# A change to a kernel

A Trainium2 kernel in raw Bass. Each change is traced through the code before it is run; then its result is given, and at the end why.

## The inputs

From the reference program:

~~~python
kernel_name = 'mk_decoder_preln_d2_seqx_r8_2b75ac'
~~~

The reference program's inputs, by name, type and shape:

~~~text
x: float32 [1, 1024, 128]
ctx_1024: float32 [1, 6404, 128]
L0_attn_Wq: float32 [128, 128]
L0_attn_bq: float32 [128]
L0_attn_Wk: float32 [128, 128]
L0_attn_bk: float32 [128]
L0_attn_Wv: float32 [128, 128]
L0_attn_bv: float32 [128]
L0_attn_Wfb: float32 [256, 128]
L0_attn_bfb: float32 [128]
L0_attn_Wo: float32 [128, 128]
L0_attn_bo: float32 [128]
L0_attn_g1: float32 [128]
L0_attn_b1: float32 [128]
L0_attn_g2: float32 [128]
L0_attn_b2: float32 [128]
L0_xattn_Wq: float32 [128, 128]
L0_xattn_bq: float32 [128]
L0_xattn_Wk: float32 [128, 128]
L0_xattn_bk: float32 [128]
L0_xattn_Wv: float32 [128, 128]
L0_xattn_bv: float32 [128]
L0_xattn_gamma: float32 [128]
L0_xattn_beta: float32 [128]
L0_ffn_w_freq_real: float32 [128, 128]
L0_ffn_w_freq_imag: float32 [128, 128]
L0_ffn_bias: float32 [128]
L1_attn_q_proj: float32 [128, 128]
L1_attn_k_proj: float32 [128, 128]
L1_attn_v_proj: float32 [128, 128]
L1_attn_o_proj: float32 [128, 128]
L1_xattn_W: float32 [128, 128]
L1_xattn_b: float32 [128]
L1_ffn_W1: float32 [8, 128, 512]
L1_ffn_b1: float32 [8, 512]
L1_ffn_W2: float32 [8, 512, 128]
L1_ffn_b2: float32 [8, 128]
L1_ffn_gate_W: float32 [128, 8]
L1_ffn_shared_W: float32 [128, 128]
L1_ffn_shared_b: float32 [128]
L1_ffn_gamma: float32 [128]
L1_ffn_beta: float32 [128]
~~~

## The kernel

This version passes the check below. Parts that the changes do not touch are left out, as marked.

~~~python
from contextlib import ExitStack
import concourse.bass as bass
from concourse import mybir
ALU = mybir.AluOpType
ACT = mybir.ActivationFunctionType
AX = mybir.AxisListType
F32 = mybir.dt.float32
F16 = mybir.dt.float16
BF16 = mybir.dt.bfloat16
P = 128
TOKENS = 1024
TT = TOKENS // P
HALF = 512
HT = HALF // P
# ... lines 15 to 19 left out
HPG = HEADS // GROUPS
STRIP = 32
EXPERTS, HIDDEN = 8, 512
HC = HIDDEN // P
# ... lines 24 to 26 left out
SQ = ["ident", "L0_attn_Wq", "L0_attn_Wk", "L0_attn_Wv", "blocks", "wfb_f", "wfb_r", "L0_attn_Wo", "L0_xattn_Wq",
      "xwk_t", "L0_xattn_Wv", "wr", "wi", "cos", "sin", "nsin", "wqc_t", "wkc_t", "wvc_t", "woc_t", "w1x_t",
      "L1_xattn_W", "L1_ffn_shared_W"]
COLS = ["L0_attn_bq", "L0_attn_bk", "L0_attn_bv", "L0_attn_g1", "L0_attn_b1", "L0_attn_g2", "L0_attn_b2",
        "L0_xattn_bq", "L0_xattn_bk", "L1_xattn_b"]
ROWS = ["L0_attn_bfb", "L0_attn_bo", "L0_xattn_bv", "L0_xattn_gamma", "L0_xattn_beta", "L0_ffn_bias",
        "L1_ffn_shared_b", "L1_ffn_gamma", "L1_ffn_beta"]
WSCALE = 64.0
def decoder_kernel(nc, a, out):
    with ExitStack() as ctx:
        def sb(name, shape, dt=F32):
            return ctx.enter_context(nc.sbuf_tensor(name, shape, dt))
        def sem(name):
            return ctx.enter_context(nc.semaphore(name))
        PS = ctx.enter_context(nc.psum_tensor("PS", [P, 8, HALF], F32))
        X = sb("X", [P, TT, P])
        XN = sb("XN", [P, TT, P])
        XT = sb("XT", [P, TOKENS])
        NAT = sb("NAT", [P, TT, P])
        BIG = sb("BIG", [P, (KT + 1) * HALF])
# ... lines 47 to 52 left out
        RM = sb("RM", [P, 2, HALF])
        LS = sb("LS", [P, 2, HALF])
# ... lines 55 to 66 left out
        SQUARES = sb("SQUARES", [P, len(SQ), P])
        W = {n: SQUARES[:, k, :] for k, n in enumerate(SQ)}
        COLUMNS = sb("COLUMNS", [P, len(COLS)])
        C = {n: COLUMNS[:, k:k + 1] for k, n in enumerate(COLS)}
        ROWS_ALL = sb("ROWS_ALL", [P, len(ROWS), P])
        R = {n: ROWS_ALL[:, k, :] for k, n in enumerate(ROWS)}
# ... lines 73 to 86 left out
        ident = W["ident"]
# ... lines 88 to 94 left out
        def norm_stage(src, dst, eps, scale=1.0, bias=0.0, turn=True, loaded=None, alongside=None):
# ... lines 96 to 124 left out
                def _(pool):
                    for h in range(2):
                        own = slice(h * HT, (h + 1) * HT)
                        pool.wait_ge(s_var, 2 * n + h + 1)
                        pool.tensor_tensor(RS[:, own], VE[:, own], NEGHALF[:, own], ALU.pow).then_inc(s_rstd, 1)
# ... lines 130 to 133 left out
                    def _(pe):
                        for t in range(TT):
                            pe.wait_ge(s_normed, n * TT + t + 1)
                            pe.transpose(PS[:, t // HT, (t % HT) * P:(t % HT + 1) * P], dst[:, t, :],
                                         ident[:, :]).then_inc(s_turned, 1)
                    @block.scalar
                    def _(act):
                        for h in range(2):
                            act.wait_ge(s_turned, turns * TT + (h + 1) * HT)
                            act.activation(XT[:, h * HALF:(h + 1) * HALF], PS[:, h, :], ACT.Identity,
                                           bias=bias, scale=scale).then_inc(s_xt, 1)
        CN = work(0, KT, P)
# ... lines 146 to 149 left out
            def _(sp):
                sp.dma_start(X[:, :, :], a["x"][0].rearrange("(t p) d -> p t d", p=P)).then_inc(s_x, 16)
                sp.dma_start(SQUARES[:, 0:EARLY, :], a["squares"][:, 0:EARLY, :]).then_inc(s_sq, 16)
                sp.dma_start(CN, ctx_main).then_inc(s_ctx, 16)
                sp.dma_start(VTAIL[:, :], ctx_tail).then_inc(s_ctx, 16)
                sp.dma_start(SQUARES[:, EARLY:, :], a["squares"][:, EARLY:, :]).then_inc(s_late, 16)
                sp.dma_start(BF_ALL[:, :, :], a["bf_squares"]).then_inc(s_mask, 16)
            @block.scalar
            def _(act):
                act.dma_start(COLUMNS[:, :], a["columns"]).then_inc(s_vec, 16)
                act.dma_start(ROWS_ALL[:, :, :].rearrange("p k d -> p (k d)"), a["rows"].partition_broadcast(P)
                              ).then_inc(s_vec, 16)
            @block.gpsimd
            def _(pool):
                pool.memset(NEGHALF[:, :], -0.5).then_inc(s_const, 1)
                pool.memset(ONES[:, :], 1.0).then_inc(s_const, 1)
# ... lines 166 to 185 left out
        with nc.Block() as block:
            @block.tensor
            def _(pe):
# ... lines 189 to 203 left out
                for t in range(TT):
# ... lines 205 to 207 left out
                    pe.matmul(o, XT[:, t * P:(t + 1) * P], ident[:, :], start=False, stop=True).then_inc(s_lz, 1)
            @block.gpsimd
            def _(pool):
                for v in (LQ, LK, LV):
                    pool.memset(v[:, 0:2], 0.0).then_inc(s_pad, 1)
                    pool.memset(v[:, PADW - 2:PADW], 0.0).then_inc(s_pad, 1)
            @block.scalar
            def _(act):
                for i, (v, b) in enumerate(((LQ, "L0_attn_bq"), (LK, "L0_attn_bk"), (LV, "L0_attn_bv"))):
                    for h in range(2):
                        act.wait_ge(s_lp, 2 * i + h + 1)
                        act.activation(v[:, 2 + h * HALF:2 + (h + 1) * HALF], PS[:, 2 * i + h, :], ACT.Identity,
                                       bias=C[b][:, 0:1]).then_inc(s_lq, 1)
                for n in range(9):
                    act.wait_ge(s_lsc, n + 1)
                    act.activation(PR[:, n // 3, (n % 3) * CW:(n % 3 + 1) * CW], PS[:, n % 6, 0:CW],
                                   ACT.Copy).then_inc(s_lev, 1)
                for j in range(3):
                    act.wait_ge(s_lch, 3 + j)
                    act.activation(PR[:, j, :], PR[:, j, :], ACT.Exp, scale=float(HD) ** -0.5).then_inc(s_lexp, 1)
            @block.vector
            def _(dve):
                dve.wait_ge(s_lq, 4)
                dve.wait_ge(s_pad, 4)
                for j in range(3):
                    dve.tensor_tensor(PR[:, j, :], LQ[:, 1:PADW - 1], LK[:, j:j + TOKENS + 2],
                                      ALU.mult).then_inc(s_prod, 1)
# ... lines 235 to 243 left out
                dve.tensor_tensor(LM, PR[:, 0, :], PR[:, 1, :], ALU.add).then_inc(s_lch, 1)
                dve.wait_ge(s_lch, 6)
                dve.tensor_tensor(LM, LM, PR[:, 2, :], ALU.add).then_inc(s_lch, 1)
# ... lines 247 to 250 left out
                for j in range(3):
                    dve.tensor_tensor(PR[:, j, :], PR[:, j, :], LV[:, j:j + TOKENS + 2], ALU.mult).then_inc(s_lch, 1)
                dve.wait_ge(s_lch, 10)
                dve.tensor_tensor(LA, PR[:, 0, :], PR[:, 1, :], ALU.add).then_inc(s_lch, 1)
                dve.wait_ge(s_lch, 12)
                dve.tensor_tensor(LA, LA, PR[:, 2, :], ALU.add).then_inc(s_lch, 1)
                dve.wait_ge(s_lch, 13)
                dve.tensor_tensor(LA, LA, LM, ALU.mult).then_inc(s_la, 1)
                for h in range(2):
                    dve.wait_ge(s_lz, (h + 1) * HT)
                    dve.tensor_tensor(NAT[:, h * HT:(h + 1) * HT, :],
                                      PS[:, h, :].rearrange("p (t d) -> p t d", d=P),
                                      R["L0_attn_bfb"][:, :].unsqueeze(1).broadcast_to([P, HT, P]),
                                      ALU.add).then_inc(s_lzc, 1)
        norm_stage(NAT, NAT, 1e-6, scale=C["L0_attn_g2"][:, 0:1], bias=C["L0_attn_b2"][:, 0:1], alongside=late_loads)
        lin = {"n": 0}
        s_lin, s_linb, s_ling, s_linx, s_lwait = (sem(n) for n in ("linear_done", "linear_biased", "linear_gelu", "linear_added", "linear_weights"))
        def linear_stage(weight, bias_row, gelu, meanwhile=None):
# ... lines 269 to 272 left out
            with nc.Block() as block:
# ... lines 274 to 276 left out
                def _(pe):
                    for t in range(TT):
                        pe.matmul(PS[:, t // HT, (t % HT) * P:(t % HT + 1) * P], XT[:, t * P:(t + 1) * P],
                                  weight, start=True, stop=True).then_inc(s_lin, 1)
                @block.vector
                def _(dve):
                    for h in range(2):
                        dve.wait_ge(s_lin, n * TT + (h + 1) * HT)
                        dve.tensor_tensor(NAT[:, h * HT:(h + 1) * HT, :],
                                          PS[:, h, :].rearrange("p (t d) -> p t d", d=P),
                                          bias_row.unsqueeze(1).broadcast_to([P, HT, P]),
                                          ALU.add).then_inc(s_linb, 1)
                    for h in range(2):
# ... lines 290 to 294 left out
                        dve.tensor_tensor(v, v, NAT[:, h * HT:(h + 1) * HT, :], ALU.add).then_inc(s_linx, 1)
                if gelu:
                    @block.scalar
                    def _(act):
                        for h in range(2):
                            act.wait_ge(s_linb, 2 * n + h + 1)
                            v = NAT[:, h * HT:(h + 1) * HT, :]
                            act.activation(v, v, ACT.Gelu).then_inc(s_ling, 1)
        linear_stage(W["L0_attn_Wo"][:, :], R["L0_attn_bo"][:, :], True)
        LOTS = (KT + 3) // 4
        with nc.Block() as block:
            @block.tensor
            def _(pe):
                pe.wait_ge(s_ctx, 32)
                for b in range(LOTS):
                    if b >= 4:
                        pe.wait_ge(s_ctx_lo, b - 3)
                    for t in range(4 * b, min(4 * b + 4, KT)):
                        mm = pe.transpose(PS[:, b % 4, (t % 4) * P:(t % 4 + 1) * P], CN[:, t, :], ident[:, :])
                    mm.then_inc(s_ctx_turned, 1)
                pe.transpose(PS[:, 4, 0:TAIL], VTAIL[:, :], ident[0:TAIL, 0:TAIL]).then_inc(s_ctx_turned, 1)
# ... lines 316 to 321 left out
            def _(act):
                for b in range(LOTS + 1):
                    src, cols = part(b)
                    act.wait_ge(s_ctx_turned, b + 1)
                    act.activation(CTH[:, cols], src, ACT.Copy).then_inc(s_ctx_hi, 1)
            @block.vector
            def _(dve):
                for b in range(LOTS + 1):
                    src, cols = part(b)
                    dve.wait_ge(s_ctx_hi, b + 1)
                    dve.tensor_tensor(CTL[:, cols], src, CTH[:, cols], ALU.subtract).then_inc(s_ctx_lo, 1)
        s_q, s_qs, s_qf, s_qh, s_ql, s_cb, s_cbs = (sem(n) for n in (
            "cross_q", "cross_q_biased", "cross_q_folded", "cross_q_high", "cross_q_low", "cross_key_bias", "cross_key_bias_kept"))
        s_sc, s_scc, s_mx, s_mxf, s_mt, s_mr, s_dg, s_mb = (sem(n) for n in (
            "cross_scores", "cross_scores_copied", "cross_max", "cross_max_joined", "cross_max_turned",
            "cross_max_rows", "cross_max_diagonal", "cross_max_spread"))
        s_sub, s_pr, s_pv, s_sv, s_sp, s_ot = (sem(n) for n in (
            "cross_shifted", "cross_probs", "cross_values", "cross_sum_vector", "cross_sum_pool", "cross_out_turned"))
        s_va, s_vb = sem("values_in_a"), sem("values_in_b")
        s_l, s_rl, s_on, s_of = sem("cross_sums"), sem("cross_sum_recip"), sem("cross_out"), sem("cross_finished")
        QF = work(KT * HALF - TOKENS, TOKENS)
        CB = sb("CB", [P, TT])
        xc = {"n": 0}
        def query_stage(w_query, query_bias, w_fold, key_bias):
            n = xc["n"]
            with nc.Block() as block:
                @block.tensor
                def _(pe):
                    for h in range(2):
                        pe.matmul(PS[:, h, :], w_query, XT[:, h * HALF:(h + 1) * HALF], start=True,
                                  stop=True).then_inc(s_q, 1)
                    for h in range(2):
                        pe.wait_ge(s_qs, 2 * n + h + 1)
                        pe.matmul(PS[:, 2 + h, :], w_fold, QF[:, h * HALF:(h + 1) * HALF], start=True,
                                  stop=True).then_inc(s_qf, 1)
                    for t in range(TT):
                        mm = pe.matmul(PS[:, 4, t:t + 1], QF[:, t * P:(t + 1) * P], key_bias, start=True, stop=True)
                    mm.then_inc(s_cb, 1)
                @block.scalar
                def _(act):
                    for h in range(2):
                        act.wait_ge(s_q, 2 * n + h + 1)
                        act.activation(QF[:, h * HALF:(h + 1) * HALF], PS[:, h, :], ACT.Identity,
                                       bias=query_bias).then_inc(s_qs, 1)
                    for h in range(2):
                        act.wait_ge(s_qf, 2 * n + h + 1)
                        act.activation(QH[:, h * HALF:(h + 1) * HALF], PS[:, 2 + h, :], ACT.Copy).then_inc(s_qh, 1)
                @block.vector
                def _(dve):
                    for h in range(2):
                        dve.wait_ge(s_qh, 2 * n + h + 1)
                        dve.tensor_tensor(QL[:, h * HALF:(h + 1) * HALF], PS[:, 2 + h, :],
                                          QH[:, h * HALF:(h + 1) * HALF], ALU.subtract).then_inc(s_ql, 1)
                    dve.wait_ge(s_cb, n + 1)
                    dve.tensor_copy(CB[:, :], PS[:, 4, 0:TT]).then_inc(s_cbs, 1)
# ... lines 377 to 383 left out
        def attend_stage(values_of, scores_of):
# ... lines 385 to 406 left out
            with nc.Block() as block:
# ... lines 408 to 423 left out
                def _(pe):
# ... lines 425 to 452 left out
                    if v is not None:
# ... lines 454 to 460 left out
                        for k in range(HT):
                            for e in summed:
                                mm = pe.matmul(PS[:, 7, v * HT + k:v * HT + k + 1], LS[:, e, k * P:(k + 1) * P],
                                               ONES[:, 0:1], start=(e == summed[0]), stop=(e == 1))
                        mm.then_inc(s_l, 1)
                    if s is not None:
# ... lines 467 to 470 left out
                        for k in range(HT):
                            mm = pe.transpose(PS[:, 7, k * P:(k + 1) * P], RM[:, 0, k * P:(k + 1) * P], ident[:, :])
                        mm.then_inc(s_mt, 1)
# ... lines 474 to 477 left out
                def _(act):
# ... lines 479 to 499 left out
                    if s is not None:
                        for u in range(copy_lag):
                            keep(STEPS, u - copy_lag)
                        if v is not None:
# ... lines 504 to 511 left out
                def _(dve):
# ... lines 513 to 515 left out
                    def add(i, u, first):
# ... lines 517 to 519 left out
                        if first and k == 0:
                            dve.tensor_copy(LS[:, 0, :], slot(j)).then_inc(s_sv, 1)
                        else:
                            dve.wait_ge(s_sv, dbase + i * len(dsums) + k)
                            dve.tensor_tensor(LS[:, 0, :], slot(j), LS[:, 0, :], ALU.add).then_inc(s_sv, 1)
                    def maximum(i, u, first):
# ... lines 526 to 528 left out
                        if first and u < 2:
# ... lines 530 to 533 left out
                    def part(i, u, first):
                        if v is not None:
                            shift(i, u)
                            if u - 2 in dsums:
                                add(i, u - 2, first)
                            if u == STEP - 1:
                                for w in dsums:
                                    if w + 2 >= STEP:
                                        add(i, w, first)
                        if s is not None and not (first and u < max_lag):
                            maximum(i, u - max_lag, first)
                    in_steps(dve, part)
                    if v is not None:
                        dve.tensor_tensor(tail_slot, tail_slot, PS[0:TAIL, 6, :], ALU.subtract).then_inc(s_sub, 1)
                    if s is not None:
# ... lines 549 to 555 left out
                    if v is not None:
                        dve.wait_ge(s_l, nv + 1)
                        dve.reciprocal(RL[:, v * HT:(v + 1) * HT], PS[:, 7, v * HT:(v + 1) * HT]).then_inc(s_rl, 1)
                        if s is None:
                            keep_mix(dve)
                    if s is not None:
                        dve.wait_ge(s_mt, ns + 1)
                        dve.tensor_reduce(MX[:, :], PS[:, 7, :].rearrange("p (k q) -> p k q", q=P), AX.X,
# ... lines 564 to 566 left out
                        dve.tensor_tensor(MC[:, :], MX[:, :], cb, ALU.add).then_inc(s_mr, 1)
# ... lines 568 to 570 left out
                        for k in range(HT):
                            dve.tensor_scalar(DG[:, k, :], ident[:, :], MX[:, k:k + 1], None,
                                              ALU.mult).then_inc(s_dg, 1)
                        if v is not None:
                            keep_mix(dve)
                if v is not None:
                    @block.gpsimd
                    def _(pool):
                        def part(i, u, first):
# ... lines 580 to 584 left out
                            if first and k == 0:
                                pool.tensor_copy(LS[:, 1, :], slot(j)).then_inc(s_sp, 1)
                            else:
                                pool.wait_ge(s_sp, pbase + i * len(psums) + k)
                                pool.tensor_tensor(LS[:, 1, :], slot(j), LS[:, 1, :], ALU.add).then_inc(s_sp, 1)
                        in_steps(pool, part)
                        pool.wait_ge(s_pr, vbase + TILES)
                        pool.wait_ge(s_sp, pbase + STEPS * len(psums))
                        l = LS[0:TAIL, 1, :]
                        pool.tensor_tensor(l, tail_slot, l, ALU.add).then_inc(s_sp, 1)
        def attend():
# ... lines 596 to 606 stand in the diff
                        pe.matmul(PS[:, t // HT, (t % HT) * P:(t % HT + 1) * P], OT[:, t * P:(t + 1) * P],
                                  w_value, start=True, stop=True).then_inc(s_on, 1)
                @block.vector
                def _(dve):
                    for t in range(TT):
                        dve.wait_ge(s_on, n * TT + (t // HT + 1) * HT)
                        dve.tensor_scalar(NAT[:, t, :], PS[:, t // HT, (t % HT) * P:(t % HT + 1) * P],
                                          RL[:, t:t + 1], None, ALU.mult).then_inc(s_of, 1)
            xc["n"] += 1
# ... lines 616 to 623 left out
        KS = work16(8192, PAIRS_ALL, TOKENS)
        VA = work(12288, TT, HEADS, STRIP)
# ... lines 626 to 629 left out
        AT = [AT3[:, g, :] for g in range(GROUPS - 1)] + [OT[:, :]]
# ... lines 631 to 637 left out
        s_cq0, s_ck1, s_cv0 = (sem(n) for n in ("causal_q_cleared", "causal_k_ones", "causal_v_set"))
# ... lines 639 to 647 left out
        norm_stage(X, XN, 1e-5)
        query_stage(W["L0_xattn_Wq"][:, :], C["L0_xattn_bq"][:, 0:1], W["xwk_t"][:, :], C["L0_xattn_bk"][:, 0:1])
        attend()
        mix_stage(W["L0_xattn_Wv"][:, :], ones_in_values)
        s_ew = sem("elementwise_chain")
        ew = {"n": 0}
        def elementwise_stage(ops):
            with nc.Block() as block:
                @block.vector
                def _(dve):
                    for o, i0, i1, op in ops:
                        if ew["n"]:
                            dve.wait_ge(s_ew, ew["n"])
                        dve.tensor_tensor(o, i0, i1, op).then_inc(s_ew, 1)
                        ew["n"] += 1
        def over_tokens(row):
            return row[:, :].unsqueeze(1).broadcast_to([P, TT, P])
        N3, X3, XN3 = NAT[:, :, :], X[:, :, :], XN[:, :, :]
        elementwise_stage([(N3, N3, over_tokens(R["L0_xattn_bv"]), ALU.add), (N3, N3, XN3, ALU.add)])
        norm_stage(NAT, NAT, 1e-5, turn=False)
        elementwise_stage([(N3, N3, over_tokens(R["L0_xattn_gamma"]), ALU.mult),
                           (N3, N3, over_tokens(R["L0_xattn_beta"]), ALU.add), (X3, X3, N3, ALU.add)])
        s_fa, s_fac, s_fm, s_fmc = (sem(n) for n in ("mix_parts", "mix_parts_copied", "mix_matrix", "mix_matrix_copied"))
        with nc.Block() as block:
            block.gpsimd(clear_queries)
            @block.tensor
            def _(pe):
                pe.matmul(PS[:, 0, 0:P], W["wr"][:, :], W["cos"][:, :], start=True, stop=False)
                pe.matmul(PS[:, 0, 0:P], W["wi"][:, :], W["sin"][:, :], start=False, stop=True).then_inc(s_fa, 1)
                pe.matmul(PS[:, 1, 0:P], W["wi"][:, :], W["cos"][:, :], start=True, stop=False)
                pe.matmul(PS[:, 1, 0:P], W["wr"][:, :], W["nsin"][:, :], start=False, stop=True).then_inc(s_fa, 1)
                pe.wait_ge(s_fac, 2)
                pe.matmul(PS[:, 2, 0:P], AMT[:, 0, :], W["cos"][:, :], start=True, stop=False)
                pe.matmul(PS[:, 2, 0:P], AMT[:, 1, :], W["nsin"][:, :], start=False, stop=True).then_inc(s_fm, 1)
            @block.scalar
            def _(act):
                for k in range(2):
                    act.wait_ge(s_fa, k + 1)
                    act.activation(AMT[:, k, :], PS[:, k, 0:P], ACT.Copy).then_inc(s_fac, 1)
                act.wait_ge(s_fm, 1)
                act.activation(MIX[:, :], PS[:, 2, 0:P], ACT.Copy, scale=1.0 / P).then_inc(s_fmc, 1)
        norm_stage(X, XN, 1e-5)
        linear_stage(MIX[:, :], R["L0_ffn_bias"][:, :], False, lambda pool: ones_in_keys(pool, 0))
        norm_stage(X, XN, 1e-5)
        s_cp, s_ch, s_cr1, s_cm, s_cl, s_cv, s_cst, s_cst2 = (sem(n) for n in (
            "causal_projected", "causal_high", "causal_rest", "causal_middle", "causal_low", "causal_values",
            "causal_stacked", "causal_keys_high_stacked"))
        with nc.Block() as block:
# ... lines 696 to 709 left out
            def _(pool):
                ones_in_keys(pool, 1)
                stack(pool, KS, KP, 1, (0, 2, 4), ((s_ch, 4),), s_cst2)
            @block.tensor
            def _(pe):
                for u in range(4):
                    w = W["wqc_t"] if u < 2 else W["wkc_t"]
                    pe.matmul(PS[:, u, :], w[:, :], XT[:, (u % 2) * HALF:(u % 2 + 1) * HALF], start=True,
                              stop=True).then_inc(s_cp, 1)
                for t in range(TT):
                    pe.matmul(PS[:, 4 + t // HT, (t % HT) * P:(t % HT + 1) * P], XT[:, t * P:(t + 1) * P],
                              W["wvc_t"][:, :], start=True, stop=True).then_inc(s_cp, 1)
# ... lines 722 to 725 left out
            def _(act):
                for u in range(4):
                    act.wait_ge(s_cp, u + 1)
                    act.activation(parts(u)[0], PS[:, u, :], ACT.Copy).then_inc(s_ch, 1)
                for u in range(4):
                    act.wait_ge(s_cr1, u + 1)
                    act.activation(parts(u)[1], RST[:, u % 2, :], ACT.Copy).then_inc(s_cm, 1)
                stack(act, KS, KP, 1, (1, 5, 3), ((s_ch, 4), (s_cm, 4), (s_cl, 4)), s_cst)
# ... lines 734 to 758 left out
            def _(sp):
                stack(sp, QS, QP, 0, (0, 1, 3, 2, 5, 4), ((s_ch, 2), (s_cm, 2), (s_cl, 2)), s_cst)
        s_c1, s_c1m, s_c1j, s_c1k, s_c1n, s_c1q = (sem(n) for n in (
            "causal_rows", "causal_rows_used", "causal_row_max_joined", "causal_max_rest", "causal_max_part",
            "causal_q_with_max"))
        s_c2, s_c2e, s_c2v, s_c2a = (sem(n) for n in ("causal_scores", "causal_probs", "causal_mixed", "causal_mix_kept"))
        SHORT_AT_END = 2
        LOT = ([(g, 0) for g in range(GROUPS - SHORT_AT_END)] + [(g, 1) for g in range(GROUPS)]
# ... lines 767 to 782 left out
        def columns(h, k):
            first = max(0, k * P - h * HALF)
# ... lines 785 to 814 left out
        with nc.Block() as block:
            @block.tensor
            def _(pe):
                def pass1(j):
# ... lines 819 to 821 left out
                    if item[0] == "turn":
                        pe.wait_ge(s_c1n, 3 * (item[1] + 1))
                        for t in range(HT):
                            mm = pe.matmul(PS[0:3 * HPG, b, t * P:(t + 1) * P],
                                           MXP[:, t, :, :].rearrange("p i k -> p (i k)"), IDB[:, :],
                                           start=True, stop=True)
                        mm.then_inc(s_c1, 1)
# ... lines 829 to 837 left out
                def scores(n, pair):
                    lot, k = STEPS2[n]
                    g, h = LOT[lot]
                    first, width = columns(h, k)
# ... lines 842 to 849 left out
                    for a in range(2):
                        mm = pe.matmul(PS[:, b + a, 0:width], KS[:, 2 * g + pair, k * P:(k + 1) * P],
                                       QS[:, g * HPG + 2 * pair + a, h * HALF + first:(h + 1) * HALF],
                                       start=not diagonal, stop=True, skip_group_check=True)
                    mm.then_inc(s_c2, 1)
                def values(n):
                    lot, k = STEPS2[n]
                    g, h = LOT[lot]
                    first, width = columns(h, k)
# ... lines 859 to 861 left out
                    for i in range(HPG):
                        mm = pe.matmul(PS[STRIP * i:STRIP * (i + 1), 6, first:HALF], VA[:, k, g * HPG + i, :],
                                       PB[:, n % 3, i, 0:width], start=(k == 0),
                                       stop=(k == (h + 1) * HT - 1), skip_group_check=True)
                    mm.then_inc(s_c2v, 1)
# ... lines 867 to 886 left out
            def _(act):
# ... lines 888 to 891 left out
                for n in range(N2):
                    lot, k = STEPS2[n]
                    first, width = columns(LOT[lot][1], k)
# ... lines 895 to 905 left out
            def _(dve):
# ... lines 907 to 912 left out
                for j, item in enumerate(ITEMS):
# ... lines 914 to 923 left out
                    dve.tensor_reduce(MXC[:, lot, t % HT, i:i + 1, c], PS[:, BANK[j], 0:row_width(t, c)], AX.X,
                                      ALU.max).then_inc(s_c1m, 1)
            @block.gpsimd
            def _(pool):
                for lot, (g, h) in enumerate(LOT):
# ... lines 929 to 935 left out
                    pool.tensor_scalar(MXN[:, :, :], maxima, -1.0, None, ALU.mult).then_inc(s_c1k, 1)
# ... lines 937 to 951 left out
            def _(sp):
                for lot, (g, h) in enumerate(LOT):
                    sp.wait_ge(s_c1m, ITEMS.index(("turn", lot)) + 1)
                    if lot >= 1:
                        sp.wait_ge(s_c1q, 16 * HPG * lot)
                    for i in range(HPG):
                        row = HROWS * (i % 2) + MAXROW
                        sp.dma_start(QS[row:row + 3, g * HPG + i, h * HALF:(h + 1) * HALF],
                                     MP[3 * i:3 * (i + 1), :]).then_inc(s_c1q, 16)
        s_ct1, s_cr, s_ca, s_ct2, s_ca2, s_co, s_cx = (sem(n) for n in (
# ... lines 962 to 966 left out
        with nc.Block() as block:
            @block.tensor
            def _(pe):
                for t in range(TT):
                    if t >= 4:
                        pe.wait_ge(s_ca, t - 3)
                    for g in range(GROUPS):
                        mm = pe.transpose(PS[:, t % 4, g * P:(g + 1) * P], AT[g][:, t * P:(t + 1) * P], ident[:, :])
                    mm.then_inc(s_ct1, 1)
                for t in range(TT):
                    pe.wait_ge(s_ca, t + 1)
                    pe.transpose(PS[:, 4 + t // HT, (t % HT) * P:(t % HT + 1) * P], AN[:, t, :],
                                 ident[:, :]).then_inc(s_ct2, 1)
                for t in range(TT):
                    pe.wait_ge(s_ca2, t // HT + 1)
                    pe.matmul(PS[:, 6 + t // HT, (t % HT) * P:(t % HT + 1) * P], ANT[:, t * P:(t + 1) * P],
                              W["woc_t"][:, :], start=True, stop=True).then_inc(s_co, 1)
            @block.scalar
            def _(act):
                for h in range(2):
                    act.wait_ge(s_ct2, (h + 1) * HT)
                    act.activation(ANT[:, h * HALF:(h + 1) * HALF], PS[:, 4 + h, :], ACT.Copy).then_inc(s_ca2, 1)
            @block.vector
            def _(dve):
                for t in range(TT):
                    src = PS[:, t % 4, :].rearrange("p (h s) -> p h s", s=STRIP)
                    dve.wait_ge(s_ct1, t + 1)
                    dve.reciprocal(RN[:, t, :], src[:, :, HD]).then_inc(s_cr, 1)
                    dve.wait_ge(s_cr, t + 1)
                    dve.tensor_tensor(AN[:, t, :].rearrange("p (h d) -> p h d", d=HD), src[:, :, 0:HD],
                                      RN[:, t, :].unsqueeze(2).broadcast_to([P, HEADS, HD]),
                                      ALU.mult).then_inc(s_ca, 1)
                for h in range(2):
# ... lines 1000 to 1011 stand in the diff
        B1 = work(7168, EXPERTS * HC)
        B1S = work(7208, 2, HC)
        B2 = work(7232, P)
        GW = work(7360, EXPERTS)
        LG = work(7424, TT, EXPERTS)
        G1 = work(7488, TT, EXPERTS, EXPERTS)
        G2 = work(8000, TT, EXPERTS, EXPERTS)
        LOW = work(8512, EXPERTS, EXPERTS)
        RK = work(8576, TT, EXPERTS)
        S8 = work(8640, TT)
        CMB = work(8704, TT, EXPERTS)
        CMT = work(8768, TOKENS)
# ... lines 1024 to 1028 left out
        s_wa, s_wb, s_ws, s_wh, s_wl, s_xh, s_xl = (sem(n) for n in (
# ... lines 1030 to 1032 left out
        def load_expert(sp, e, k):
            s = s_wa if k == 0 else s_wb
            sp.dma_start(RAW[:, k, 0, :], a["L1_ffn_W1"][bass.ds(e, 1), :, :].rearrange("e d h -> d (e h)")
                         ).then_inc(s, 16)
            sp.dma_start(RAW[:, k, 1, :].rearrange("p (c d) -> p c d", d=P),
                         a["L1_ffn_W2"][bass.ds(e, 1), :, :].rearrange("e (c p) d -> p (e c) d", p=P)
                         ).then_inc(s, 16)
        def split_expert(pool, i, k):
            e = i * 2 + k
            def by(k):
                return FACTORS[:, k:k + 1].unsqueeze(2).broadcast_to([P, 2, HIDDEN])
            raw, high, low = RAW[:, k, :, :], WH[:, k, :, :], WL[:, k, :, :]
            pool.wait_ge(s_wa if k == 0 else s_wb, 32 * i + 32)
            pool.tensor_tensor(raw, raw, by(1), ALU.mult).then_inc(s_ws, 1)
            pool.wait_ge(s_ws, e + 1)
# ... lines 1048 to 1074 stand in the diff
                for t in range(TT):
                    mm = pe.matmul(PS[:, 0, t * EXPERTS:(t + 1) * EXPERTS], XT[:, t * P:(t + 1) * P], GW,
                                   start=True, stop=True)
                mm.then_inc(s_gl, 1)
                for t in range(TT):
# ... lines 1080 to 1095 stand in the diff
                def chained(instruction):
                    instruction.then_inc(s_gc, 1)
                    steps[0] += 1
                def across(v):
                    return v.unsqueeze(2).broadcast_to([P, TT, EXPERTS])
                for h in range(2):
                    half = slice(h * HALF, (h + 1) * HALF)
                    dve.wait_ge(s_xh, h + 1)
                    dve.tensor_tensor(XL[:, half], XT[:, half], XH[:, half], ALU.subtract).then_inc(s_xl, 1)
                dve.wait_ge(s_gl, 1)
                dve.tensor_reduce(S8, PS[:, 0, 0:TT * EXPERTS].rearrange("p (t e) -> p t e", e=EXPERTS), AX.X,
                                  ALU.max).then_inc(s_gc, 1)
# ... lines 1108 to 1113 stand in the diff
                dve.reciprocal(S8, S8).then_inc(s_gc, 1)
                dve.wait_ge(s_gc, 4)
                dve.tensor_tensor(LG, LG, across(S8), ALU.mult).then_inc(s_gc, 1)
                dve.wait_ge(s_gc, 5)
                mine = LG.unsqueeze(3).broadcast_to([P, TT, EXPERTS, EXPERTS])
                other = LG.unsqueeze(2).broadcast_to([P, TT, EXPERTS, EXPERTS])
                dve.tensor_tensor(G1, other, mine, ALU.is_gt).then_inc(s_gc, 1)
                dve.tensor_tensor(G2, other, mine, ALU.is_equal).then_inc(s_gc, 1)
                dve.wait_ge(s_gc, 7)
                dve.wait_ge(s_gw, 48)
                dve.tensor_tensor(G2, G2, LOW.unsqueeze(1).broadcast_to([P, TT, EXPERTS, EXPERTS]),
                                  ALU.mult).then_inc(s_gc, 1)
                dve.wait_ge(s_gc, 8)
                dve.tensor_tensor(G1, G1, G2, ALU.add).then_inc(s_gc, 1)
                dve.wait_ge(s_gc, 9)
                dve.tensor_reduce(RK, G1, AX.X, ALU.add).then_inc(s_gc, 1)
                dve.wait_ge(s_gc, 10)
                dve.scalar_tensor_tensor(out=CMB, in0=RK, scalar=1.5, in1=LG, op0=ALU.is_lt,
                                         op1=ALU.mult).then_inc(s_gc, 1)
                dve.wait_ge(s_gc, 11)
                dve.tensor_reduce(S8, CMB, AX.X, ALU.add).then_inc(s_gc, 1)
                dve.wait_ge(s_gc, 12)
# ... lines 1136 to 1156 stand in the diff
                    half = slice(h * HALF, (h + 1) * HALF)
# ... lines 1158 to 1167 stand in the diff
            @block.sync
            def _(sp):
                with sp.Fori(1, PAIRS) as i:
                    for k in range(2):
                        sp.wait_ge(s_wl, i * 2 + k - 1)
# ... lines 1173 to 1178 stand in the diff
                        split_expert(pool, i, k)
            @block.tensor
            def _(pe):
                def product(o, high, low, rhs_high, rhs_low, start, stop):
                    pe.matmul(o, high, rhs_high, start=start, stop=False)
                    pe.matmul(o, high, rhs_low, start=False, stop=False)
                    return pe.matmul(o, low, rhs_high, start=False, stop=stop)
                def hidden(i, k, first):
                    slot, h = k // 2, k % 2
# ... lines 1188 to 1190 left out
                    for c in range(HC):
                        if not (first and k == 0):
                            pe.wait_ge(s_hh, (i * UPP + k - 1) * HC + c + 1)
                        cols = slice(c * P, (c + 1) * P)
                        product(PS[:, c, :], WH[:, slot, 0, cols], WL[:, slot, 0, cols], XH[:, half], XL[:, half],
                                True, True).then_inc(s_h, 1)
                def output(i, k, early):
                    slot, h = k // 2, k % 2
                    pe.wait_ge(s_hl, (i * UPP + k + 1) * HC)
                    if not early:
                        pe.wait_ge(s_acc, (i * UPP + k - 1) * HT)
                    for t in range(HT):
                        for c in range(HC):
                            cols, mine = slice(c * P, (c + 1) * P), slice(t * P, (t + 1) * P)
# ... lines 1205 to 1213 stand in the diff
                            output(i - 1, UPP - 1, False)
                step(0, True)
                with pe.Fori(1, PAIRS) as i:
                    step(i, False)
                output(PAIRS - 1, UPP - 1, False)
            @block.scalar
            def _(act):
                def step(i, first):
                    for k in range(UPP):
                        slot, h = k // 2, k % 2
                        if h == 0:
                            act.activation(B1S[:, slot, :], B1[:, bass.ds(i * (2 * HC) + slot * HC, HC)],
                                           ACT.Copy).then_inc(s_bc, 1)
                            act.wait_ge(s_bc, i * 2 + slot + 1)
                        if not (first and k < 2):
                            act.wait_ge(s_y, (i * UPP + k - 1) * HT)
                        for c in range(HC):
                            act.wait_ge(s_h, (i * UPP + k) * HC + c + 1)
                            bias = B1S[:, slot, c:c + 1]
                            act.activation(HID[:, h, c, :], PS[:, c, :], ACT.Gelu, bias=bias,
# ... lines 1234 to 1244 stand in the diff
                        dve.wait_ge(s_hh, (i * UPP + k) * HC + c + 1)
                        dve.tensor_tensor(HL[:, h, c, :], HID[:, h, c, :], HH[:, h, c, :],
                                          ALU.subtract).then_inc(s_hl, 1)
                def accumulate(i, k):
                    slot, h = k // 2, k % 2
                    dve.wait_ge(s_y, (i * UPP + k + 1) * HT)
                    for t in range(HT):
                        v = ACC[:, h * HT + t, :]
                        dve.scalar_tensor_tensor(out=v, in0=PS[:, 4 + k % 2, t * P:(t + 1) * P],
                                                 scalar=CMB[:, h * HT + t, bass.ds(i * 2 + slot, 1)], in1=v,
                                                 op0=ALU.mult, op1=ALU.add).then_inc(s_acc, 1)
# ... lines 1256 to 1265 stand in the diff
                accumulate(PAIRS - 1, UPP - 1)
        norm_stage(ACC, NAT, 1e-5, turn=False)
        elementwise_stage([(N3, N3, over_tokens(R["L1_ffn_gamma"]), ALU.mult),
                           (N3, N3, over_tokens(R["L1_ffn_beta"]), ALU.add), (X3, X3, N3, ALU.add)])
        with nc.Block() as block:
            @block.sync
            def _(sp):
                sp.dma_start(out[0].rearrange("(t p) d -> p t d", p=P), X[:, :, :]).then_inc(s_out, 16)
                sp.wait_ge(s_out, 16)
def kernel(**inputs):
# ... lines 1276 to 1282 left out
    f["w1x_t"] = f["L1_xattn_W"].T
# ... lines 1284 to 1287 left out
    f["b1_cols"] = f["L1_ffn_b1"].reshape(EXPERTS * HC, P).T
    k = np.arange(P)
    turn = 2.0 * np.pi * (np.outer(k, k) % P) / P
    f["ident"] = np.eye(P, dtype=np.float32)
# ... lines 1292 to 1302 left out
    e = np.arange(EXPERTS)
    f["lower"] = (e[None, :] < e[:, None]).astype(np.float32).reshape(-1)
    used = ("x", "ctx_1024", "squares", "bf_squares", "columns", "rows", "lower", "b1_cols", "L1_ffn_b2", "L1_ffn_gate_W",
# ... lines 1306 to 1316 left out
~~~

## The check

Each version is built for the chip and then run in the instruction-level simulator with its race detector on. The run must end, and the outputs must be finite and agree with the reference within bounds. A version can fail by a data race, a semaphore race, a deadlock, NaN or inf, wrong values, a read of memory that it has not written, or a refusal by the build. The simulator fills memory that was never written with NaN and refuses most reads of bytes that still belong to an earlier tile. The race detector takes semaphore waits and drains, with what follows from them, as order. Queue order serves between TensorE's matmuls and transposes, except in the row-tile case below; on another engine it does not order a compute instruction's write after an earlier compute instruction's read, whatever the distance. It also counts as data races, when nothing orders them, two engines on one PSUM bank and 32-partition quadrant, reads included; two matmuls from different row tiles of one tiling mode into one bank and quadrant; and two Pool instructions in which different Q7 cores both read or both write the same 16 partitions, the cores being counted from each operand's start partition. A wait on an engine's compute instruction covers its earlier compute instructions. Most reads of SBUF or PSUM bytes last written under another tensor's name are refused, padding included.

## Change 1, to the kernel above

~~~diff
--- before.py
+++ after.py
@@ -596,11 +596,13 @@
             attend_stage(None, 0)
             attend_stage(0, 1)
             attend_stage(1, None)
-        def mix_stage(w_value, meanwhile=None):
+        def mix_stage(w_value, meanwhile=None, loads=None):
             n = xc["n"]
             with nc.Block() as block:
                 if meanwhile is not None:
                     block.gpsimd(meanwhile)
+                if loads is not None:
+                    block.sync(loads)
                 @block.tensor
                 def _(pe):
                     for t in range(TT):
@@ -1000,12 +1002,6 @@
                     dve.wait_ge(s_co, (h + 1) * HT)
                     v = X[:, h * HT:(h + 1) * HT, :]
                     dve.tensor_tensor(v, PS[:, 6 + h, :].rearrange("p (t d) -> p t d", d=P), v, ALU.add).then_inc(s_cx, 1)
-        norm_stage(X, XN, 1e-5)
-        query_stage(W["w1x_t"][:, :], C["L1_xattn_b"][:, 0:1], W["L1_xattn_W"][:, :], C["L1_xattn_b"][:, 0:1])
-        attend()
-        mix_stage(ident[:, :])
-        elementwise_stage([(X3, X3, N3, ALU.add)])
-        norm_stage(X, XN, 1e-5)
         ACC = work(0, TT, P)
         HID = work(1024, 2, HC, HALF)
         RAW = work(5120, 2, 2, HIDDEN)
@@ -1048,27 +1044,29 @@
             pool.tensor_tensor(high, raw, by(0), ALU.mult).then_inc(s_wh, 1)
             pool.wait_ge(s_wh, e + 1)
             pool.tensor_tensor(low, raw, high, ALU.subtract).then_inc(s_wl, 1)
-        s_fs, s_gw, s_b1, s_gl, s_gc, s_ge, s_ct, s_ctc, s_sg, s_b2 = (sem(n) for n in (
-            "factors_set", "gate_loaded", "hidden_biases_loaded", "gate_logits", "gate_chain", "gate_exp", "combine_turned", "combine_kept",
+        s_fs, s_sb, s_gw, s_b1, s_gl, s_gc, s_ge, s_ct, s_ctc, s_sg, s_b2 = (sem(n) for n in (
+            "factors_set", "shared_biased", "gate_loaded", "hidden_biases_loaded", "gate_logits", "gate_chain", "gate_exp", "combine_turned", "combine_kept",
             "shared_gelu", "bias_mixed"))
+        def load_gate_and_first(sp):
+            sp.dma_start(GW, a["L1_ffn_gate_W"]).then_inc(s_gw, 16)
+            sp.dma_start(LOW.rearrange("p a b -> p (a b)"), a["lower"].partition_broadcast(P)).then_inc(s_gw, 16)
+            sp.dma_start(B2[0:EXPERTS, :], a["L1_ffn_b2"]).then_inc(s_gw, 16)
+            load_expert(sp, 0, 0)
+            sp.dma_start(B1, a["b1_cols"]).then_inc(s_b1, 16)
+            load_expert(sp, 1, 1)
+        norm_stage(X, XN, 1e-5)
+        query_stage(W["w1x_t"][:, :], C["L1_xattn_b"][:, 0:1], W["L1_xattn_W"][:, :], C["L1_xattn_b"][:, 0:1])
+        attend()
+        mix_stage(ident[:, :], loads=load_gate_and_first)
+        elementwise_stage([(X3, X3, N3, ALU.add)])
+        norm_stage(X, XN, 1e-5)
         with nc.Block() as block:
-            @block.sync
-            def _(sp):
-                sp.dma_start(B2[0:EXPERTS, :], a["L1_ffn_b2"]).then_inc(s_gw, 16)
-                sp.dma_start(GW, a["L1_ffn_gate_W"]).then_inc(s_gw, 16)
-                sp.dma_start(LOW.rearrange("p a b -> p (a b)"), a["lower"].partition_broadcast(P)).then_inc(s_gw, 16)
-                load_expert(sp, 0, 0)
-                load_expert(sp, 1, 1)
-                sp.dma_start(B1, a["b1_cols"]).then_inc(s_b1, 16)
-                sp.wait_ge(s_gw, 48)
-                sp.wait_ge(s_b1, 16)
             @block.gpsimd
             def _(pool):
                 pool.memset(FACTORS[:, 0:1], 1.0).then_inc(s_fs, 1)
                 pool.memset(FACTORS[:, 1:2], WSCALE).then_inc(s_fs, 1)
                 pool.wait_ge(s_fs, 2)
                 split_expert(pool, 0, 0)
-                split_expert(pool, 0, 1)
             @block.tensor
             def _(pe):
                 pe.wait_ge(s_gw, 48)
@@ -1080,16 +1078,6 @@
                     mm = pe.matmul(PS[:, 1 + t // HT, (t % HT) * P:(t % HT + 1) * P], XT[:, t * P:(t + 1) * P],
                                    W["L1_ffn_shared_W"][:, :], start=True, stop=True)
                 mm.then_inc(s_gl, 1)
-                pe.wait_ge(s_gc, 14)
-                for t in range(TT):
-                    mm = pe.transpose(PS[0:EXPERTS, 3 + t // HT, (t % HT) * P:(t % HT + 1) * P], CMB[:, t, :],
-                                      ident[:, :])
-                mm.then_inc(s_ct, 1)
-                pe.wait_ge(s_ctc, 1)
-                for t in range(TT):
-                    mm = pe.matmul(PS[:, 5 + t // HT, (t % HT) * P:(t % HT + 1) * P],
-                                   CMT[0:EXPERTS, t * P:(t + 1) * P], B2[0:EXPERTS, :], start=True, stop=True)
-                mm.then_inc(s_b2, 1)
             @block.vector
             def _(dve):
                 steps = [0]
@@ -1108,6 +1096,11 @@
                 dve.wait_ge(s_gc, 1)
                 dve.tensor_tensor(LG, PS[:, 0, 0:TT * EXPERTS].rearrange("p (t e) -> p t e", e=EXPERTS),
                                   across(S8), ALU.subtract).then_inc(s_gc, 1)
+                dve.wait_ge(s_gl, 2)
+                dve.tensor_tensor(NAT[:, :, :].rearrange("p (h t) d -> p h t d", h=2),
+                                  PS[:, 1:3, :].rearrange("p h (t d) -> p h t d", d=P),
+                                  R["L1_ffn_shared_b"][:, :].unsqueeze(1).unsqueeze(1).broadcast_to([P, 2, HT, P]),
+                                  ALU.add).then_inc(s_sb, 1)
                 dve.wait_ge(s_ge, 1)
                 dve.tensor_reduce(S8, LG, AX.X, ALU.add).then_inc(s_gc, 1)
                 dve.wait_ge(s_gc, 3)
@@ -1136,21 +1129,6 @@
                 dve.reciprocal(S8, S8).then_inc(s_gc, 1)
                 dve.wait_ge(s_gc, 13)
                 dve.tensor_tensor(CMB, CMB, across(S8), ALU.mult).then_inc(s_gc, 1)
-                dve.wait_ge(s_ct, 1)
-                dve.tensor_copy(CMT[0:EXPERTS, :].rearrange("p (h q) -> p h q", h=2),
-                                PS[0:EXPERTS, 3:5, :]).then_inc(s_ctc, 1)
-                dve.tensor_scalar(CMB, CMB, 1.0 / WSCALE, None, ALU.mult).then_inc(s_ctc, 1)
-                dve.wait_ge(s_gl, 2)
-                dve.tensor_tensor(NAT[:, :, :].rearrange("p (h t) d -> p h t d", h=2),
-                                  PS[:, 1:3, :].rearrange("p h (t d) -> p h t d", d=P),
-                                  R["L1_ffn_shared_b"][:, :].unsqueeze(1).unsqueeze(1).broadcast_to([P, 2, HT, P]),
-                                  ALU.add).then_inc(s_gc, 1)
-                dve.wait_ge(s_sg, 1)
-                dve.wait_ge(s_b2, 1)
-                dve.scalar_tensor_tensor(out=ACC.rearrange("p t d -> p (t d)").rearrange("p (h q) -> p h q", h=2),
-                                         in0=NAT[:, :, :].rearrange("p t d -> p (t d)").rearrange(
-                                             "p (h q) -> p h q", h=2),
-                                         scalar=0.5, in1=PS[:, 5:7, :], op0=ALU.mult, op1=ALU.add).then_inc(s_gc, 1)
             @block.scalar
             def _(act):
                 for h in range(2):
@@ -1158,10 +1136,10 @@
                     act.activation(XH[:, half], XT[:, half], ACT.Copy).then_inc(s_xh, 1)
                 act.wait_ge(s_gc, 2)
                 act.activation(LG, LG, ACT.Exp).then_inc(s_ge, 1)
-                act.wait_ge(s_gc, 15)
+                act.wait_ge(s_sb, 1)
                 act.activation(NAT[:, :, :], NAT[:, :, :], ACT.Gelu).then_inc(s_sg, 1)
-        s_bc, s_h, s_hg, s_hh, s_hl, s_y, s_acc = (sem(n) for n in (
-            "expert_biases_set", "expert_hidden", "expert_gelu", "expert_gelu_high", "expert_gelu_low", "expert_out", "expert_added"))
+        s_ai, s_bc, s_h, s_hg, s_hh, s_hl, s_y, s_acc = (sem(n) for n in (
+            "accumulator_started", "expert_biases_set", "expert_hidden", "expert_gelu", "expert_gelu_high", "expert_gelu_low", "expert_out", "expert_added"))
         PAIRS = EXPERTS // 2
         UPP = 4
         with nc.Block() as block:
@@ -1173,6 +1151,7 @@
                         load_expert(sp, i * 2 + k, k)
             @block.gpsimd
             def _(pool):
+                split_expert(pool, 0, 1)
                 with pool.Fori(1, PAIRS) as i:
                     for k in range(2):
                         pool.wait_ge(s_y, HT * (UPP * (i - 1) + 2 * k + 2))
@@ -1205,9 +1184,21 @@
                             mm = product(PS[:, 4 + k % 2, mine], HH[:, h, c, mine], HL[:, h, c, mine],
                                          WH[:, slot, 1, cols], WL[:, slot, 1, cols], c == 0, c == HC - 1)
                         mm.then_inc(s_y, 1)
+                def mix_biases():
+                    for t in range(TT):
+                        mm = pe.transpose(PS[0:EXPERTS, 4 + t // HT, (t % HT) * P:(t % HT + 1) * P], CMB[:, t, :],
+                                          ident[:, :])
+                    mm.then_inc(s_ct, 1)
+                    pe.wait_ge(s_ctc, 1)
+                    for t in range(TT):
+                        mm = pe.matmul(PS[:, 6 + t // HT, (t % HT) * P:(t % HT + 1) * P],
+                                       CMT[0:EXPERTS, t * P:(t + 1) * P], B2[0:EXPERTS, :], start=True, stop=True)
+                    mm.then_inc(s_b2, 1)
                 def step(i, first):
                     for k in range(UPP):
                         hidden(i, k, first)
+                        if first and k == 0:
+                            mix_biases()
                         if k > 0:
                             output(i, k - 1, first and k - 1 < 2)
                         elif not first:
@@ -1234,11 +1225,19 @@
                                            scale=1.0 / WSCALE).then_inc(s_hg, 1)
                             act.activation(HH[:, h, c, :], PS[:, c, :], ACT.Gelu, bias=bias,
                                            scale=1.0 / WSCALE).then_inc(s_hh, 1)
+                act.wait_ge(s_b1, 16)
                 step(0, True)
                 with act.Fori(1, PAIRS) as i:
                     step(i, False)
             @block.vector
             def _(dve):
+                def start_accumulator():
+                    dve.wait_ge(s_sg, 1)
+                    dve.wait_ge(s_b2, 1)
+                    dve.scalar_tensor_tensor(out=ACC.rearrange("p t d -> p (t d)").rearrange("p (h q) -> p h q", h=2),
+                                             in0=NAT[:, :, :].rearrange("p t d -> p (t d)").rearrange(
+                                                 "p (h q) -> p h q", h=2),
+                                             scalar=0.5, in1=PS[:, 6:8, :], op0=ALU.mult, op1=ALU.add).then_inc(s_ai, 1)
                 def low(i, k):
                     h = k % 2
                     for c in range(HC):
@@ -1256,10 +1255,16 @@
                 def step(i, first):
                     for k in range(UPP):
                         low(i, k)
+                        if first and k == 0:
+                            start_accumulator()
                         if k > 0:
                             accumulate(i, k - 1)
                         elif not first:
                             accumulate(i - 1, UPP - 1)
+                dve.wait_ge(s_ct, 1)
+                dve.tensor_copy(CMT[0:EXPERTS, :].rearrange("p (h q) -> p h q", h=2),
+                                PS[0:EXPERTS, 4:6, :]).then_inc(s_ctc, 1)
+                dve.tensor_scalar(CMB, CMB, 1.0 / WSCALE, None, ALU.mult).then_inc(s_ctc, 1)
                 step(0, True)
                 with dve.Fori(1, PAIRS) as i:
                     step(i, False)
~~~

### Trace

1. Hunks in order.
 - `mix_stage` gains `loads`, run on the sync engine of that Block.
 - The L1 cross-attention calls move below the `work` definitions.
 - `s_sb` is new. The gate, LOW, B2, expert 0, B1 and expert 1 loads move into `load_gate_and_first`, issued during the L1 `mix_stage`. The old `sp.wait_ge(s_gw, 48)` and `sp.wait_ge(s_b1, 16)` go.
 - `split_expert(pool, 0, 1)` moves to the expert Block.
 - The CMB transposes (were banks 3, 4) and B2 matmuls (were banks 5, 6) move there as `mix_biases`, now on banks 4, 5 and 6, 7.
 - The shared bias add into NAT moves up in the DVE chain and signals `s_sb` instead of `s_gc`. ACT waits on `s_sb`.
 - CMT copy, CMB scaling and the ACC start move to DVE in the expert Block. `s_ai` is new. ACT gains `act.wait_ge(s_b1, 16)`.

2. Early loads: do they overwrite live bytes? Targets are GW 7360, LOW 8512, B2 7232, RAW 5120 to 7168 and B1 from 7168, all `work` views. The printed part of `mix_stage` reads `OT`, `w_value` and `RL`, and writes NAT and PSUM. The attend Blocks precede it. The definitions of `work`, `OT` and norm scratch are left out, so no overlap is asserted.

3. Removed DMA waits. `s_gw` receives 3 x 16 = 48, and PE and DVE both wait for 48 before reading GW, LOW and, later, B2. B1 is read by ACT's `B1S` copy, after `act.wait_ge(s_b1, 16)`. RAW slots 0 and 1 are read after `pool.wait_ge(s_wa if k == 0 else s_wb, 32 * i + 32)`, which is 32 for the first pair, the sum of two DMAs. Every moved load has a full-count wait.

4. Gate Block counts. `s_gc` is 1 after the max reduce and 2 after the subtract; the NAT add no longer counts. The sum gives 3, the reciprocal 4, and the chain reaches 14 at the CMB multiply. The old add was increment 15, so nothing before it shifts. ACT waits 2, raises `s_ge`, then waits `s_sb` 1 for Gelu. DVE's add waits `s_gl` 2, after the shared matmuls into banks 1 and 2. PE waits on nothing late, so no cycle forms.

5. Pool's later split. For e = 1 it waits `s_wb` 32, `s_ws` 2 and `s_wh` 2, and raises `s_wl` to 2. FACTORS was set in the previous Block. SP in trip i = 1 waits `s_wl` 1 and then 2 before refilling RAW slots; in trip 3, 5 and 6. Does PE's unit k = 2 wait for slot 1? The deciding lines of `hidden` are left out, so this is not judged.

6. `mix_biases`. PE runs hidden(0,0) on banks 0 to 3, then transposes into banks 4, 5 and raises `s_ct`. DVE waits `s_ct` 1, copies banks 4, 5 to CMT and raises `s_ctc` to 1. PE waits 1 and multiplies into 6, 7. Can output(0,0) on bank 4 collide with DVE's copy? It is queued after `pe.wait_ge(s_ctc, 1)`, so the copy is finished. ACT reads only banks 0 to 3 here. Hidden(0,0) needs nothing from DVE, so DVE's wait on `s_ct` is met.

7. CMB scaling in place. It overwrites what the transposes read, but `s_ct` 1 is on the last transpose. Does accumulate(0,0) see the scaled values? The Trainium skill's VectorE page says a same-engine read-after-write is not made safe by the DRAIN. The path here: scaling precedes low(0,0) on DVE; PE's output(0,0) waits `s_hl` >= (0 + 0 + 1) x 4 = 4, which covers it; DVE then waits `s_y` 4. The scaling is ordered.

8. The same question for ACC. DVE order is: low(0,0) with `s_hl` 1 to 4, `start_accumulator` writing all of ACC with `s_ai`, low(0,1) with `s_hl` 5 to 8, accumulate(0,0). The last reads and rewrites `ACC[:, h * HT + t, :]` for slices 0 to 3.
 - Its wait is `dve.wait_ge(s_y, 4)`. PE's output(0,0) is `early`, so it skips `s_acc`, and needs `s_hl` 4, raised by low(0,0) before `start_accumulator`.
 - Low(0,1) waits `s_hh` 5 to 8. ACT raises those after `s_h` 5 to 8; for k = 1 its `s_y` wait is skipped. PE's hidden(0,1) waits `s_hh` 1 to 4. None of these follows `start_accumulator`.
 - `s_ai` is a new name; the diff increments it once and nowhere waits on it.
 So the write of ACC and accumulate(0,0)'s read and write are connected only by DVE queue order.

9. Does the distance rescue it? Four subtractions stand between, and the Trainium skill's VectorE page reports that one intervening DVE operation removed the stale read in its measurement. The check, however, counts semaphore waits and drains as order, with queue order named as serving for TensorE. The simulated value may well be right while the pair is still reported.

10. Later trips. Accumulate(0,1) waits `s_y` 8; output(0,1) waits `s_hl` 8, raised after `start_accumulator`, so slices 4 to 7 are covered. Accumulate(0,2) waits `s_y` 12, behind `s_acc` 4. The final accumulate(3,3) waits `s_y` 64 and output(3,3) waits `s_acc` (12 + 3 - 1) x 4 = 56. Only the first unit is exposed.

11. Weighing: the loads' waits, counts, banks and the CMB path close on printed lines. Besides what steps 2 and 5 leave unjudged, what stays open is the ACC start against accumulate(0,0), a read-after-write and write-after-write on VectorE with no wait, present on every schedule. A data race is the likely first failure; the remaining doubt is whether the detector accepts the four-instruction distance for a read after a write.

Verdict before the run: it fails with a data race (chance of passing: 24 in 100).

### Result

The version failed with a data race.

~~~text
RaceCondition: Single-core race (core 0)
READ(BIG) without proper synchronization with prior op WRITE(BIG) which is DVE instruction #1047, but this READ is only synchronized with DVE instructions through #1046.
Prior Instruction I-9460 : DVE TensorScalarPtr wait:S[bias_mixed]>=1 out=[dt.float32@BIG_set:[[26112, 128], [1, 1024]]] in=[dt.float32@NAT_set:[[1024, 128], [1, 1024]], 0.5, dt.float32@PS_set+3072:[[4096, 128], [1, 1024]]] op0=AluOpType.mult reverse0=False op1=AluOpType.add reverse1=False apply_transpose=False is_tensor_scalar_addr=False is_scalar_tensor_tensor=True is_tensor_tensor_scan=False negate_second_output=False  update:S[accumulator_started]++1
Current Instruction I-9470 : DVE TensorScalarPtr wait:S[expert_out]>=4 out=[dt.float32@BIG_set:[[26112, 128], [1, 128]]] in=[dt.float32@PS_set+2048:[[4096, 128], [1, 128]], dt.float32@BIG_set+8704:[[26112, 128], [1, 1]], dt.float32@BIG_set:[[26112, 128], [1, 128]]] op0=AluOpType.mult reverse0=False op1=AluOpType.add reverse1=False apply_transpose=False is_tensor_scalar_addr=False is_scalar_tensor_tensor=True is_tensor_tensor_scan=False negate_second_output=False  update:S[expert_added]++1
~~~

## Trying a fix

Step 8 found this fault: #1047 is `start_accumulator`'s write, raising accumulator_started (`s_ai`); the reader waits only for expert_out 4, which covers DVE through #1046. The repair needs a wait on `s_ai`; directly before accumulate(0,0), it leaves low(0,1) unheld.

~~~diff
--- before.py
+++ after.py
@@ -1258,4 +1258,6 @@
                         if first and k == 0:
                             start_accumulator()
+                        if first and k == 1:
+                            dve.wait_ge(s_ai, 1)
                         if k > 0:
                             accumulate(i, k - 1)
~~~

The wait for `s_ai` 1 covers the whole write of ACC before accumulate(0,0) touches it. `s_ai` rises once, after `s_sg` and `s_b2`, and neither of those depends on an accumulate, so no cycle forms; the wait stands outside the loop. The remaining risk is a fault hidden behind this one, chiefly in the left-out lines of `hidden`, where PE has to wait for expert 1's later split. Such a wait is likely there, since every later expert needs one. Chance of passing: 89 in 100.

The patched version passed the check.

The run confirms that the wait on `s_ai` closes the reported pair and that no second fault shows in this check; the patched version was not run on a chip. The patch cures the fault: the added line orders exactly the ACC write before accumulate(0,0) and takes back no part of the change. The same wait at the end of `start_accumulator` would also serve, but would hold low(0,1) too. The try's "needs a wait on `s_ai`" is too strict: at the same place a drain, or a wait for `s_hl` 5, would also order the write, since low(0,1) raises `s_hl` 5 after it. The forecast's wait in `hidden` is a guess at left-out lines, as it says, and was not tested alone.

## Why change 1 failed

The deciding rule comes from the check's statement: semaphore waits and drains, with what follows from them, count as order, and between compute instructions queue order serves only for TensorE's matmuls and transposes, the row-tile case apart. A wait on a DVE instruction covers those queued before it, not those after.

In the kernel before the change, the ACC write sat in the earlier gate Block. There it came before low(0,0) in DVE's queue, so the chain from `s_y` 4 back to `s_hl` 4 covered it, whatever the Block boundary adds. The change put it after low(0,0), behind the increment that this chain reaches.

The Trainium skill's VectorE page measured one intervening DVE operation removing the stale read. With four here, harm on a chip is unsettled and not run.

The trace in hindsight. Step 8 decided it, and its counts hold. So do those of step 10: output(0,1) needs `s_hl` 8, output(3,3) needs `s_acc` 56, and accumulate(3,3) waits `s_y` 64.

The result settles step 9's doubt: four intervening DVE instructions did not satisfy the check. Steps 2 and 5 left overlap and PE's slot wait open because their lines are left out; the patched version keeps those loads and the later split, and passes the check.

To carry over. When a write moves later in the queue that it shares with its consumers, on an engine other than TensorE, trace the first consumer's semaphore chain back and check that it reaches an increment raised by that write or by a compute instruction queued after it, or that a drain stands between. An increment on the new semaphore without a wait orders nothing.
